# Vision tower: patch embedding, gated attention block and top-one routed experts

A Trainium2 kernel in raw Bass, and a series of changes to it. Each change is traced through the code, then its result is given.

The first phase walks eight groups of eight images through a three-stage software pipeline, so that one step works on the front part of one group, the attention of the group before it and the routing and shared expert of the one before that. It stores scaled rows and base rows in two DRAM buffers and keeps a one-hot routing table in `hot`. The second phase sorts rows into slots of 128 rows per expert, and for each slot the pool engine gathers rows, the tensor, scalar and vector engines compute the expert, and the pool engine scatters `rows` to `out`. Slot buffers such as `xg`, `bg`, `rows`, `take_i` and `put_i` have four columns, reused every four slots, and `banks[e]` alternates between two. Within a phase, every ordering across engines is a hand-written semaphore count, with initial credits on `s_xs_out` and `s_base_out` in the first phase and on `s_y`, `s_y_mm` and `s_stored` in the second.

## The inputs

The reference program's inputs, by name, type and shape:

~~~text
x: float32 [64, 3, 96, 96]
cls_tok: float32 [1, 1, 256]
L0_tok_W_lin: float32 [256, 768]
L0_tok_b_lin: float32 [256]
L0_tok_class_token: float32 [1, 1, 256]
L0_tok_position_embeddings: float32 [1, 37, 256]
L0_attn_W_up: float32 [256, 1024]
L0_attn_conv_w: float32 [4, 512]
L0_attn_conv_b: float32 [512]
L0_attn_Wq: float32 [128, 4, 4]
L0_attn_Wk: float32 [128, 4, 4]
L0_attn_Wv: float32 [128, 4, 4]
L0_attn_W_ig: float32 [1536, 4]
L0_attn_b_ig: float32 [4]
L0_attn_W_fg: float32 [1536, 4]
L0_attn_b_fg: float32 [4]
L0_attn_norm_w: float32 [512]
L0_attn_skip: float32 [512]
L0_attn_W_down: float32 [512, 256]
L0_ffn_gate_w: float32 [256, 32]
L0_ffn_shared_gate_w: float32 [256, 512]
L0_ffn_shared_up_w: float32 [256, 512]
L0_ffn_shared_down_w: float32 [512, 256]
L0_ffn_routed_gate_w: float32 [32, 256, 512]
L0_ffn_routed_up_w: float32 [32, 256, 512]
L0_ffn_routed_down_w: float32 [32, 512, 256]
~~~

## The kernel

This version passes the check below. Parts that the changes do not touch are left out, as marked.

~~~python
from contextlib import ExitStack
from collections import namedtuple
import numpy as np
import concourse.bass as bass
from concourse import mybir
B, C, HW, P = 64, 3, 96, 16
HP = HW // P
N = HP * HP
S = N + 2
F = C * P * P
D = 256
INNER, NH, PH, PD = 512, 4, 128, 4
TAPS = 4
I = 512
E = 32
T = B * S
GS = 8
G = B // GS
GT = GS * S
TS = 2
R = TS * S
NT = GS // TS
TILES = B // TS
KF, KD, KI = F // 128, D // 128, INNER // 128
SLOT = 128
SLOTS = (T + E * (SLOT - 1)) // SLOT
SLOTS += -SLOTS % 4
LEVELS = T // SLOT
WCOLS = 2 * KD * I + KI * D
MASKED = -1.0e30
NOWHERE = 1.0e6
Group = namedtuple("Group", "n p")
def groups_phase(nc, patches, w_lin, pos, cols, w_up, conv, chan, wq, wk, wv, wvt, w_gates, b_gates,
                 w_down, w_route, w_sgu, w_sd, xs_dram, base_dram, hot, banks):
    f32, bf16, u32 = mybir.dt.float32, mybir.dt.bfloat16, mybir.dt.uint32
    ALU, ACT, AX = mybir.AluOpType, mybir.ActivationFunctionType, mybir.AxisListType
    fb, ab, mb = banks[0:2], banks[2:6], banks[6:8]
    with ExitStack() as ctx:
        def sb(name, shape, dt=f32):
            return ctx.enter_context(nc.sbuf_tensor(name, shape, dt))
        def sem(name):
            return ctx.enter_context(nc.semaphore(name))
# ... lines 43 to 102 left out
        stats_h = sb("stats_h", [R, NT, NH, 6])
        mv_h = sb("mv_h", [R, NT, NH, 2])
        var_h = sb("var_h", [R, NT, NH])
        rstd_h = sb("rstd_h", [R, NT, NH])
        hst = sb("hst", [128, KI, GT])
        att_t = sb("att_t", [128, KD, GT])
        h2 = sb("h2", [R, 2, NT, D])
        stats2 = sb("stats2", [R, NT, 6])
        mv2 = sb("mv2", [R, NT, 2])
        rstd2 = sb("rstd2", [R, NT])
        xn2 = sb("xn2", [R, NT, D])
        xn2_t = sb("xn2_t", [128, KD, GT])
        logits = sb("logits", [R, NT, E])
        top = sb("top", [R, NT, 8])
        top_i = sb("top_i", [R, NT, 8], u32)
        top_f = sb("top_f", [R, NT])
        tanh_s = sb("tanh_s", [R, NT])
        score = sb("score", [R, NT])
        xs_rows = sb("xs_rows", [R, NT, D])
        tanh_g = sb("tanh_g", [128, 2, GT])
        silu_g = sb("silu_g", [128, 2, GT])
        act_t = sb("act_t", [128, KI, GT])
        ffn_t = sb("ffn_t", [128, KD, GT])
        base_rows = sb("base_rows", [R, NT, D])
        s_w_front = sem("s_w_front")
        s_w_att = sem("s_w_att")
        s_w_ffn = sem("s_w_ffn")
        s_passed = sem("s_passed")
        s_const = sem("s_const")
        s_prep_mm = sem("s_prep_mm")
        s_prep = sem("s_prep")
        s_patch = [sem(f"s_patch{i}") for i in range(2)]
        s_emb_mm = sem("s_emb_mm")
        s_ht = sem("s_ht")
        s_h_mm = sem("s_h_mm")
        s_hrows = sem("s_hrows")
        s_st1 = sem("s_st1")
        s_mv1 = sem("s_mv1")
        s_ve1 = sem("s_ve1")
        s_rstd1 = sem("s_rstd1")
        s_xn = sem("s_xn")
        s_xnt_mm = sem("s_xnt_mm")
        s_xnt = sem("s_xnt")
        s_up_mm = sem("s_up_mm")
        s_xm = sem("s_xm")
        s_tz = sem("s_tz")
        s_sz = sem("s_sz")
        s_conv = sem("s_conv")
        s_ty = sem("s_ty")
        s_xact = sem("s_xact")
        s_q_mm = sem("s_q_mm")
        s_q = sem("s_q")
        s_v_mm = sem("s_v_mm")
        s_v = sem("s_v")
        s_g_mm = sem("s_g_mm")
# ... lines 158 to 193 left out
        s_h2 = sem("s_h2")
        s_st2 = sem("s_st2")
        s_mv2 = sem("s_mv2")
        s_ve2 = sem("s_ve2")
        s_rstd2 = sem("s_rstd2")
        s_xn2 = sem("s_xn2")
        s_xn2t_mm = sem("s_xn2t_mm")
        s_xn2t = sem("s_xn2t")
        s_rt_mm = sem("s_rt_mm")
        s_lgt = sem("s_lgt")
        s_top = sem("s_top")
        s_topi = sem("s_topi")
        s_topf = sem("s_topf")
        s_hot = sem("s_hot")
        s_ts = sem("s_ts")
        s_score = sem("s_score")
        s_xs = sem("s_xs")
        s_xs_out = sem("s_xs_out")
        s_gu_mm = sem("s_gu_mm")
        s_tg = sem("s_tg")
        s_sg = sem("s_sg")
        s_act = sem("s_act")
        s_sd_mm = sem("s_sd_mm")
        s_ffn = sem("s_ffn")
        s_ft_mm = sem("s_ft_mm")
        s_base = sem("s_base")
        s_base_out = sem("s_base_out")
        def wait(eng, semaphore, value):
            if not isinstance(value, int) or value > 0:
                eng.wait_ge(semaphore, value)
        def wait_apart(eng, semaphore, value):
            eng.wait_ge(semaphore, value)
            if not isinstance(value, int):
                eng.sem_inc(s_passed, 1)
        def pipeline(eng, step):
            step(Group(0, 0), None, None)
            step(Group(1, 1), Group(0, 0), None)
            with eng.Fori(0, (G - 2) // 2) as j:
                step(Group(2 * j + 2, 0), Group(2 * j + 1, 1), Group(2 * j, 0))
                step(Group(2 * j + 3, 1), Group(2 * j + 2, 0), Group(2 * j + 1, 1))
            step(None, Group(G - 1, 1), Group(G - 2, 0))
            step(None, None, Group(G - 1, 1))
        with nc.Block() as block:
            @block.sync
            def _(sp):
                for dst, src in [(lin_w, w_lin), (pos_t, pos), (col_t, cols)]:
                    sp.dma_start(dst[:], src).then_inc(s_w_front, 16)
                def load_patches(f):
                    wait(sp, s_emb_mm, KD * (f.n - 1))
                    src = patches[bass.ds(f.n, 1)].rearrange("g p (k n) -> p (g k) n", k=KF)
                    sp.dma_start(patch[:, f.p], src).then_inc(s_patch[f.p], 16)
                load_patches(Group(0, 0))
                for dst, src in [(up_w, w_up), (conv_t, conv), (chan_t, chan)]:
                    sp.dma_start(dst[:], src).then_inc(s_w_front, 16)
                def step(f, a, m):
                    if f is not None and not (isinstance(f.n, int) and f.n == 0):
                        load_patches(f)
                    if m is not None:
                        sp.wait_ge(s_xs, NT * m.n + NT)
                        dst = xs_dram[bass.ds(m.n * GT, GT), :].rearrange("(j p) d -> p j d", p=R)
                        sp.dma_start(dst, xs_rows[:]).then_inc(s_xs_out, 16)
                        sp.wait_ge(s_base, 2 * m.n + 2)
                        dst = base_dram[bass.ds(m.n * GT, GT), :].rearrange("(j p) d -> p j d", p=R)
                        sp.dma_start(dst, base_rows[:]).then_inc(s_base_out, 16)
                pipeline(sp, step)
                sp.wait_ge(s_xs_out, 16 * G + 16)
                sp.wait_ge(s_base_out, 16 * G + 16)
            @block.gpsimd
            def _(pool):
                pool.sem_inc(s_xs_out, 16)
                pool.sem_inc(s_base_out, 16)
                pool.memset(ident[:], 0.0).then_inc(s_const, 1)
                pool.memset(tri[:], 1.0).then_inc(s_const, 1)
                pool.memset(mask[:], 0.0).then_inc(s_const, 1)
                pool.memset(ones[:], 1.0).then_inc(s_const, 1)
                pool.memset(minus_half[:], -0.5).then_inc(s_const, 1)
                pool.iota(iota_e[:], pattern=[[1, E]], base=0, channel_multiplier=0,
                          allow_small_or_imprecise_dtypes=True).then_inc(s_const, 1)
                pool.wait_ge(s_const, 6)
                pool.affine_select(out=ident[:], in_=ident[:], compare_op=ALU.not_equal, fill=1.0,
                                   base=0, pattern=[[-1, 128]], channel_multiplier=1).then_inc(s_const, 1)
                pool.affine_select(out=tri[:], in_=tri[:], compare_op=ALU.is_ge, fill=0.0,
                                   base=0, pattern=[[1, R]], channel_multiplier=-1).then_inc(s_const, 1)
                pool.affine_select(out=mask[:], in_=mask[:], compare_op=ALU.is_ge, fill=MASKED,
                                   base=0, pattern=[[-1, R]], channel_multiplier=1).then_inc(s_const, 1)
                pool.wait_ge(s_const, 9)
                pool.affine_select(out=tri[:, S:R], in_=tri[:, S:R], compare_op=ALU.is_ge, fill=0.0,
                                   base=-S, pattern=[[0, S]], channel_multiplier=1).then_inc(s_const, 1)
                pool.affine_select(out=mask[:, 0:S], in_=mask[:, 0:S], compare_op=ALU.is_ge, fill=MASKED,
                                   base=S - 1, pattern=[[0, S]], channel_multiplier=-1).then_inc(s_const, 1)
                def rstd1_of(f):
                    wait_apart(pool, s_mv1, NT * f.n + NT)
                    pool.tensor_scalar(rstd1[:], mv1[:, :, 1], 1e-5, None, ALU.add).then_inc(s_ve1, 1)
                    pool.wait_ge(s_ve1, f.n + 1)
                    pool.tensor_tensor(rstd1[:], rstd1[:], minus_half[:, 0:NT], ALU.pow).then_inc(s_rstd1, 1)
                def rstd2_of(m):
                    wait_apart(pool, s_mv2, NT * m.n + NT)
                    pool.tensor_scalar(rstd2[:], mv2[:, :, 1], 1e-5, None, ALU.add).then_inc(s_ve2, 1)
                    pool.wait_ge(s_ve2, m.n + 1)
                    pool.tensor_tensor(rstd2[:], rstd2[:], minus_half[:, 0:NT], ALU.pow).then_inc(s_rstd2, 1)
                def rstd_h_of(a):
                    pool.wait_ge(s_varh, a.n + 1)
                    pool.tensor_tensor(rstd_h[:].rearrange("p j h -> p (j h)"),
                                       var_h[:].rearrange("p j h -> p (j h)"),
                                       minus_half[:], ALU.pow).then_inc(s_rstdh, 1)
                def step(f, a, m):
                    if m is not None:
                        rstd2_of(m)
                    if f is not None:
                        rstd1_of(f)
                    if a is not None:
                        rstd_h_of(a)
                pipeline(pool, step)
            @block.scalar
            def _(act):
# ... lines 309 to 314 left out
                def copy(dst, src):
                    return act.activation(dst, src, ACT.Copy)
# ... lines 317 to 370 left out
                def tanh_score(m):
                    act.wait_ge(s_top, NT * m.n + NT)
                    act.activation(tanh_s[:], top[:, :, 0], ACT.Tanh, scale=0.5).then_inc(s_ts, 1)
                def tanh_g_of(m, k):
# ... lines 375 to 380 left out
                def step(f, a, m):
                    if a: q_of(a)
                    if m: xn2_t_of(m)
                    if f: h_rows_of(f)
                    if a: v_of(a)
                    if m: tanh_score(m)
                    if a: log_f(a)
                    if f: xn_t_of(f)
                    if m: tanh_g_of(m, 0)
                    if f: xm_of(f, 0)
                    if m: tanh_g_of(m, 1)
                    if f: xm_of(f, 1)
                    if m: tanh_g_of(m, 2)
                    if f: xm_of(f, 2)
                    if a: decay(a, 0)
                    if m: tanh_g_of(m, 3)
                    if f: xm_of(f, 3)
                    if a: decay(a, 1)
                    if f: tanh_y_of(f, 0)
                    if m: ffn_t_of(m)
                    if f: tanh_z_of(f, 0)
                    if a: decay(a, 2)
                    if f: tanh_z_of(f, 1)
                    if a: decay(a, 3)
                    if a:
                        exp_m_d(a)
                        for j in range(NT):
                            cw_t_of(a, j)
                    if f: tanh_z_of(f, 2)
                    if a:
                        o_of(a, 0)
                        o_of(a, 1)
                    if f: tanh_z_of(f, 3)
                    if a:
                        o_of(a, 2)
                        o_of(a, 3)
                    if f: tanh_y_of(f, 1)
                    if a: att_t_of(a)
                pipeline(act, step)
            @block.vector
            def _(dve):
# ... lines 422 to 552 left out
                def head_norm(a):
                    dve.wait_ge(s_rstdh, a.n + 1)
                    for j in range(NT):
                        for h in range(NH):
                            dve.tensor_scalar(o[:, j, h, :], o[:, j, h, :], mv_h[:, j, h, 0:1],
                                              rstd_h[:, j, h:h + 1], ALU.subtract, ALU.mult).then_inc(s_hn, 1)
                def state(a):
                    dve.wait_ge(s_skip, NH * a.n + NH)
                    for h in range(NH):
                        dve.wait_ge(s_hnt_mm, NH * a.n + h + 1)
                        dve.scalar_tensor_tensor(hst[:, h, :], ab[h][:, 0:GT], chan_t[:, h, 0:1], hst[:, h, :],
                                                 ALU.mult, ALU.add).then_inc(s_hmix, 1)
                        dve.wait_ge(s_hmix, NH * a.n + h + 1)
                        dve.tensor_tensor(hst[:, h, :], hst[:, h, :], silu_z[:, a.p, h, :],
                                          ALU.mult).then_inc(s_hst, 1)
                def h2_of(a):
                    for b in range(2):
                        dve.wait_ge(s_at_mm, 2 * a.n + b + 1)
                        dve.tensor_tensor(h2[:, a.p, 2 * b:2 * b + 2, :],
                                          ab[2 + b][0:R, :].rearrange("p (j d) -> p j d", j=2),
                                          h_rows[:, a.p, 2 * b:2 * b + 2, :], ALU.add).then_inc(s_h2, 1)
                def ln2_stats(m):
                    for j in range(NT):
                        if j % 2 == 0:
                            dve.wait_ge(s_h2, 2 * m.n + j // 2 + 1)
                        dve.bn_stats(stats2[:, j, :], h2[:, m.p, j, :]).then_inc(s_st2, 1)
                    for j in range(NT):
                        wait_apart(dve, s_st2, NT * m.n + j + 1)
                        dve.bn_aggr(mv2[:, j, :], stats2[:, j, :]).then_inc(s_mv2, 1)
                def xn2_of(m):
                    dve.wait_ge(s_rstd2, m.n + 1)
                    for j in range(NT):
                        dve.tensor_scalar(xn2[:, j, :], h2[:, m.p, j, :], mv2[:, j, 0:1], rstd2[:, j:j + 1],
                                          ALU.subtract, ALU.mult).then_inc(s_xn2, 1)
                def route(m):
                    dve.wait_ge(s_rt_mm, m.n + 1)
                    dve.tensor_copy(logits[:].rearrange("p j e -> p (j e)"), mb[0][0:R, 0:NT * E]).then_inc(s_lgt, 1)
                    wait_apart(dve, s_lgt, m.n + 1)
                    for j in range(NT):
                        dve.max(top[:, j, :], logits[:, j, :]).then_inc(s_top, 1)
                    for j in range(NT):
                        wait_apart(dve, s_top, NT * m.n + j + 1)
                        dve.max_index(top_i[:, j, :], top[:, j, :], logits[:, j, :]).then_inc(s_topi, 1)
                    dve.wait_ge(s_topi, NT * m.n + NT)
                    dve.tensor_copy(top_f[:], top_i[:, :, 0]).then_inc(s_topf, 1)
                    dve.wait_ge(s_topf, m.n + 1)
                    for j in range(NT):
                        dve.tensor_scalar(hot[:, bass.ds(NT * m.n + j, 1), :], iota_e[:].unsqueeze(1),
                                          top_f[:, j:j + 1], None, ALU.is_equal).then_inc(s_hot, 1)
                def score_rows(m):
                    dve.wait_ge(s_ts, m.n + 1)
                    dve.tensor_scalar(score[:], tanh_s[:], 1.0, 0.5, ALU.add, ALU.mult).then_inc(s_score, 1)
                    dve.wait_ge(s_score, m.n + 1)
                    dve.wait_ge(s_xs_out, 16 * m.n + 16)
                    for j in range(NT):
                        dve.tensor_scalar(xs_rows[:, j, :], xn2[:, j, :], score[:, j:j + 1], None,
                                          ALU.mult).then_inc(s_xs, 1)
                def expert_act(m, k):
                    dve.wait_ge(s_tg, KI * m.n + k + 1)
                    dve.scalar_tensor_tensor(silu_g[:, k % 2, :], tanh_g[:, k % 2, :], 1.0, mb[0][:, 0:GT],
                                             ALU.add, ALU.mult).then_inc(s_sg, 1)
                    dve.wait_ge(s_sg, KI * m.n + k + 1)
                    dve.wait_ge(s_gu_mm, 2 * KI * m.n + 2 * k + 2)
                    dve.tensor_tensor(act_t[:, k, :], silu_g[:, k % 2, :], mb[1][:, 0:GT], ALU.mult).then_inc(s_act, 1)
                def base_of(m):
                    dve.wait_ge(s_base_out, 16 * m.n + 16)
                    for b in range(2):
                        dve.wait_ge(s_ft_mm, 2 * m.n + b + 1)
                        dve.tensor_tensor(base_rows[:, 2 * b:2 * b + 2, :],
                                          mb[b][0:R, :].rearrange("p (j d) -> p j d", j=2),
                                          h2[:, m.p, 2 * b:2 * b + 2, :], ALU.add).then_inc(s_base, 1)
                def step(f, a, m):
                    if isinstance(f, Group) and isinstance(f.n, int) and f.n == 1:
                        merge_weights()
                    if m: ln2_stats(m)
                    if f: embed(f)
                    if m: xn2_of(m)
                    if f: ln1_stats(f)
                    if m: route(m)
                    if a: gates_of(a)
                    if f: xn_of(f)
                    if a: log_f(a)
                    if m: expert_act(m, 0)
                    if m: expert_act(m, 1)
                    if a:
                        a_of(a)
                        diag_of(a, 0)
                        diag_of(a, 1)
                    if m: expert_act(m, 2)
                    if f: conv_of(f, 0)
                    if a: decay(a, 0)
                    if m: expert_act(m, 3)
                    if a:
                        diag_of(a, 2)
                        decay(a, 1)
                        weigh(a, 0)
                    if f: x_act_of(f, 0)
                    if f: silu_z_of(f, 0)
                    if a:
                        diag_of(a, 3)
                        decay(a, 2)
                        weigh(a, 1)
                    if f: silu_z_of(f, 1)
                    if m:
                        base_of(m)
                        score_rows(m)
                    if a:
                        decay(a, 3)
                        norm_1(a)
                        weigh(a, 2)
                        weigh(a, 3)
                    if f: conv_of(f, 1)
                    if f: silu_z_of(f, 2)
                    if a:
                        norm_2(a)
                        head_stats(a, 0)
                        head_stats(a, 1)
                    if f: silu_z_of(f, 3)
                    if a:
                        head_stats(a, 2)
                        head_stats(a, 3)
                        head_var(a)
                        skip_of(a)
                    if f: x_act_of(f, 1)
                    if a:
                        head_norm(a)
                        state(a)
                        h2_of(a)
                pipeline(dve, step)
            @block.tensor
            def _(pe):
                pe.wait_ge(s_const, 11)
                pe.wait_ge(s_w_front, 6 * 16)
                pe.wait_ge(s_prep, 8)
# ... lines 687 to 746 left out
                def xm_tile(a, h, j):
                    return xm[:, a.p, h, TS * j:TS * j + TS, :].rearrange("p s t -> p (s t)")
# ... lines 749 to 813 left out
                def route(m):
                    pe.wait_ge(s_xn2t, KD * m.n + KD)
                    for j in range(NT):
                        for c in range(KD):
                            last = pe.matmul(mb[0][0:R, j * E:(j + 1) * E], xn2_t[:, c, j * R:(j + 1) * R],
                                             route_w[:, c], start=(c == 0), stop=(c == KD - 1))
                    last.then_inc(s_rt_mm, 1)
                def gate_up(m, k):
                    if k == 0:
                        pe.wait_ge(s_lgt, m.n + 1)
                    else:
                        pe.wait_ge(s_sg, KI * m.n + k)
# ... lines 826 to 843 left out
                def step(f, a, m):
                    if f is not None and isinstance(f.n, int) and f.n == 1:
                        merge_weights()
                    if f: embed(f)
                    if a: q_of(a)
                    if m: to_columns(mb, xn2, s_xn2, m.n, s_xn2t_mm)
                    if f: h_rows_of(f)
                    if a: v_of(a)
                    if m: route(m)
                    if a: gates_of(a)
                    if f: to_columns(fb, xn, s_xn, f.n, s_xnt_mm)
                    if m: gate_up(m, 0)
                    if f: up(f, 0)
                    if m: gate_up(m, 1)
                    if f: up(f, 1)
                    if a: f_sums(a)
                    if m: gate_up(m, 2)
                    if f: up(f, 2)
                    if a: scores(a, 0)
                    if m: gate_up(m, 3)
                    if f: up(f, 3)
                    if a: scores(a, 1)
                    if m: shared_down(m)
                    if f: up(f, 4)
                    if a: scores(a, 2)
                    if m: ffn_rows(m)
                    if f: up(f, 5)
                    if a: scores(a, 3)
                    if a:
                        for j in range(NT):
                            cw_t_of(a, j)
                    if f: up(f, 6)
                    if a:
                        heads(a, 0)
                        heads(a, 1)
                    if f: up(f, 7)
                    if a:
                        heads(a, 2)
                        heads(a, 3)
                        heads_t(a)
                        down(a)
                        att_rows(a)
                pipeline(pe, step)
def experts_phase(nc, w_exp, xs_dram, base_dram, out, hot, banks):
    f32, i32, u32, bf16 = (mybir.dt.float32, mybir.dt.int32, mybir.dt.uint32, mybir.dt.bfloat16)
    ALU, ACT, AX = mybir.AluOpType, mybir.ActivationFunctionType, mybir.AxisListType
    HALF = TILES // 2
    PART = 8
    with ExitStack() as ctx:
        def sb(name, shape, dt=f32):
            return ctx.enter_context(nc.sbuf_tensor(name, shape, dt))
        def sem(name):
            return ctx.enter_context(nc.semaphore(name))
# ... lines 897 to 923 left out
        empty = sb("empty", [128, SLOTS])
        take_f = sb("take_f", [128, SLOTS])
        put_f = sb("put_f", [128, SLOTS])
        take = sb("take", [128, SLOTS + 4], u32)
        put = sb("put", [128, SLOTS + 4], u32)
        wts = sb("wts", [128, 4, WCOLS])
        take_i = sb("take_i", [128, 4], u32)
        put_i = sb("put_i", [128, 4], u32)
        xg = sb("xg", [128, 4, D])
        bg = sb("bg", [128, 4, D])
        xg_t = sb("xg_t", [128, 2, KD, SLOT])
        tanh_e = sb("tanh_e", [128, 2, I])
        silu_e = sb("silu_e", [128, 2, I])
        act_e = sb("act_e", [128, 2, I])
        act_et = sb("act_et", [128, 2, KI, SLOT])
        rows = sb("rows", [128, 4, D])
        iota_s = sb("iota_s", [R, SLOTS])
        s_passed2 = sem("s_passed2")
        s_const2 = sem("s_const2")
        s_rank_mm = sem("s_rank_mm")
        s_tot_mm = sem("s_tot_mm")
        s_seq = sem("s_seq")
        s_table = sem("s_table")
        s_in = sem("s_in")
        s_list_mm = sem("s_list_mm")
        s_list = sem("s_list")
        s_wts = [sem(f"s_wts{i}") for i in range(4)]
        s_take = sem("s_take")
        s_put = sem("s_put")
        s_rows_in = [sem(f"s_rows_in{i}") for i in range(4)]
        s_xgt_mm = sem("s_xgt_mm")
        s_xgt = sem("s_xgt")
        s_ge_mm = sem("s_ge_mm")
        s_te = sem("s_te")
        s_se = sem("s_se")
        s_ae = sem("s_ae")
        s_aet_mm = sem("s_aet_mm")
        s_aet = sem("s_aet")
        s_y_mm = sem("s_y_mm")
        s_y = sem("s_y")
        s_out = sem("s_out")
        s_stored = sem("s_stored")
        CREDIT = 4
        def wait_apart(eng, semaphore, value):
            eng.wait_ge(semaphore, value)
            if not isinstance(value, int):
                eng.sem_inc(s_passed2, 1)
        def slots_in_use(eng):
            eng.wait_ge(s_table, 1)
            return eng.value_load(table[0:1, SLOTS:SLOTS + 1], min_val=1, max_val=SLOTS)
        def pairs(eng, pair):
            used = slots_in_use(eng)
            with eng.Fori(0, SLOTS // 4) as t:
                for first in (0, 2):
                    with eng.If(used > 4 * t + first):
                        pair(t, first)
        with nc.Block() as block:
            @block.sync
            def _(sp):
                used = slots_in_use(sp)
                with sp.Fori(0, SLOTS // 4) as t:
                    for i in range(4):
                        with sp.If(used > 4 * t + (i - i % 2)):
                            sp.wait_ge(s_y_mm, 4 * t + i + 1)
                            e = sp.value_load(table[0:1, bass.ds(4 * t + i, 1)], min_val=0, max_val=E - 1)
                            sp.dma_start(wts[:, i, :].rearrange("p (a n) -> p a n", a=1),
                                         w_exp[bass.ds(e, 1)].rearrange("e p n -> p e n")).then_inc(s_wts[i], 16)
            @block.gpsimd
            def _(pool):
                pool.memset(ident2[:], 0.0).then_inc(s_const2, 1)
                pool.memset(before[:], 1.0).then_inc(s_const2, 1)
                pool.wait_ge(s_const2, 2)
                pool.affine_select(out=before[:], in_=before[:], compare_op=ALU.is_ge, fill=0.0,
                                   base=-1, pattern=[[1, R]], channel_multiplier=-1).then_inc(s_const2, 1)
                pool.memset(ones_bf[:], 1.0).then_inc(s_const2, 1)
                pool.memset(restart[:], 1.0).then_inc(s_const2, 1)
                pool.wait_ge(s_const2, 5)
                pool.memset(restart[:, :, 0:1], 0.0).then_inc(s_const2, 1)
                pool.memset(ones_e[:], 1.0).then_inc(s_const2, 1)
                for dst, pattern, base, cm in [(levels, [[SLOT, LEVELS]], 0, 0), (iota_s, [[1, SLOTS]], 0, 0),
                                               (iota_r, [[1, SLOT]], 0, 0), (token1, [[R, TILES]], 1, 1)]:
                    pool.iota(dst[:], pattern=pattern, base=base, channel_multiplier=cm,
                              allow_small_or_imprecise_dtypes=True).then_inc(s_const2, 1)
                pool.affine_select(out=ident2[:], in_=ident2[:], compare_op=ALU.not_equal, fill=1.0,
                                   base=0, pattern=[[-1, 128]], channel_multiplier=1).then_inc(s_const2, 1)
                pool.sem_inc(s_stored, CREDIT)
                used = slots_in_use(pool)
                pool.wait_ge(s_list, 2)
                def gather(t, i):
                    k = 4 * t + i
                    pool.tensor_copy(take_i[:, i:i + 1], take[:, bass.ds(k, 1)]).then_inc(s_take, 1)
                    wait_apart(pool, s_take, k + 1)
                    pool.indirect_dma_start(xg[:, i, :], None, xs_dram,
                                            bass.IndirectOffsetOnAxis(ap=take_i[:, i:i + 1], axis=0)
                                            ).then_inc(s_rows_in[i], 16)
                    pool.indirect_dma_start(bg[:, i, :], None, base_dram,
                                            bass.IndirectOffsetOnAxis(ap=take_i[:, i:i + 1], axis=0)
                                            ).then_inc(s_rows_in[i], 16)
                def scatter(t, i):
                    k = 4 * t + i
                    pool.wait_ge(s_y, k + 3)
                    pool.tensor_copy(put_i[:, i:i + 1], put[:, bass.ds(k, 1)]).then_inc(s_put, 1)
                    wait_apart(pool, s_put, k + 1)
                    pool.indirect_dma_start(out, bass.IndirectOffsetOnAxis(ap=put_i[:, i:i + 1], axis=0),
                                            rows[:, i, :], None, bounds_check=T - 1,
                                            oob_is_err=False).then_inc(s_out, 16)
                def stored(t, i):
                    pool.wait_ge(s_out, 16 * (4 * t + i + 1))
                    pool.sem_inc(s_stored, 1)
                for i in range(2):
                    gather(0, i)
                with pool.Fori(0, SLOTS // 4) as t:
                    with pool.If(used > 4 * t + 2):
                        gather(t, 2)
                        gather(t, 3)
                    with pool.If(used > 4 * t):
                        scatter(t, 0)
                        stored(t, 0)
                        scatter(t, 1)
                    with pool.If(used > 4 * t + 4):
                        gather(t + 1, 0)
                        gather(t + 1, 1)
                    with pool.If(used > 4 * t):
                        stored(t, 1)
                    with pool.If(used > 4 * t + 2):
                        scatter(t, 2)
                        stored(t, 2)
                        scatter(t, 3)
                        stored(t, 3)
            @block.vector
            def _(dve):
                step = [0]
                def seq(op):
                    step[0] += 1
                    op.then_inc(s_seq, 1)
                    dve.wait_ge(s_seq, step[0])
                dve.sem_inc(s_y, 2)
                dve.wait_ge(s_const2, 12)
                dve.wait_ge(s_tot_mm, 1)
                for i in range(2):
                    op = dve.tensor_copy(total[:, :, i * HALF:(i + 1) * HALF],
                                         banks[2 + i][0:R, :].rearrange("p (t e) -> p e t", e=E))
                    op.then_inc(s_seq, 1)
                step[0] = 2
                dve.wait_ge(s_seq, 2)
                seq(dve.tensor_tensor_scan(upto[:].rearrange("p e t -> p (e t)"),
                                           restart[:].rearrange("p e t -> p (e t)"),
                                           total[:].rearrange("p e t -> p (e t)"), 0.0, ALU.mult, ALU.add))
                seq(dve.tensor_tensor(above[:], upto[:, :, TILES - 1:TILES].broadcast_to([R, E, LEVELS]),
                                      levels[:].unsqueeze(1).broadcast_to([R, E, LEVELS]), ALU.is_gt))
                seq(dve.tensor_reduce(n_slots[:], above[:], AX.X, ALU.add))
                seq(dve.tensor_tensor_scan(end_slot[:], ones_e[:], n_slots[:], 0.0, ALU.mult, ALU.add))
                seq(dve.tensor_tensor(ended[:], end_slot[:].unsqueeze(1).broadcast_to([R, SLOTS, E]),
                                      iota_s[:].unsqueeze(2).broadcast_to([R, SLOTS, E]), ALU.is_le))
                seq(dve.tensor_reduce(slot_e[:], ended[:], AX.X, ALU.add))
                seq(dve.tensor_scalar(table[:, 0:SLOTS], slot_e[:], float(E - 1), None, ALU.min))
# ... lines 1080 to 1099 left out
                    seq(dve.tensor_tensor(in_slot[:, part, :], iota_s[:].unsqueeze(1).broadcast_to([R, PART, SLOTS]),
                                          slot_f[:, part].unsqueeze(2).broadcast_to([R, PART, SLOTS]), ALU.is_equal))
                    seq(dve.tensor_tensor(in_slot[:, part, :], in_slot[:, part, :],
                                          token1[:, part].unsqueeze(2).broadcast_to([R, PART, SLOTS]), ALU.mult))
                    dve.tensor_tensor(in_row[:, part, :], iota_r[:].unsqueeze(1).broadcast_to([R, PART, SLOT]),
                                      row_f[:, part].unsqueeze(2).broadcast_to([R, PART, SLOT]),
                                      ALU.is_equal).then_inc(s_in, 1)
                dve.wait_ge(s_list_mm, 1)
                seq(dve.tensor_scalar(empty[:], banks[4][:, 0:SLOTS], 0.5, NOWHERE, ALU.is_lt, ALU.mult))
                seq(dve.tensor_scalar(take_f[:], banks[4][:, 0:SLOTS], -1.0, 0.0, ALU.add, ALU.max))
                seq(dve.tensor_tensor(put_f[:], take_f[:], empty[:], ALU.add))
                dve.tensor_copy(take[:, 0:SLOTS], take_f[:]).then_inc(s_list, 1)
                dve.tensor_copy(put[:, 0:SLOTS], put_f[:]).then_inc(s_list, 1)
                def pair(t, first):
                    for i in (first, first + 1):
                        k, e = 4 * t + i, i % 2
                        dve.wait_ge(s_te, k + 1)
                        dve.scalar_tensor_tensor(silu_e[:, e, :], tanh_e[:, e, :], 1.0, banks[2 + 2 * e][:, :],
                                                 ALU.add, ALU.mult).then_inc(s_se, 1)
                        dve.wait_ge(s_se, k + 1)
                        dve.wait_ge(s_ge_mm, 2 * k + 2)
                        dve.tensor_tensor(act_e[:, e, :], silu_e[:, e, :], banks[3 + 2 * e][:, :],
                                          ALU.mult).then_inc(s_ae, 1)
                    for i in (first, first + 1):
                        k, e = 4 * t + i, i % 2
                        dve.wait_ge(s_y_mm, k + 1 + CREDIT)
                        dve.wait_ge(s_rows_in[i], 32 * t + 32)
                        dve.wait_ge(s_stored, k + 1)
                        dve.scalar_tensor_tensor(rows[:, i, :], banks[e][:, 0:D], 0.5, bg[:, i, :],
                                                 ALU.mult, ALU.add).then_inc(s_y, 1)
                pairs(dve, pair)
            @block.scalar
            def _(act):
                def pair(t, first):
                    for i in (first, first + 1):
                        k, e = 4 * t + i, i % 2
                        act.wait_ge(s_xgt_mm, k + 1)
                        act.activation(xg_t[:, e].rearrange("p c n -> p (c n)"), banks[e][:, 0:D],
                                       ACT.Copy).then_inc(s_xgt, 1)
                        act.wait_ge(s_ge_mm, 2 * k + 1)
                        act.activation(tanh_e[:, e, :], banks[2 + 2 * e][:, :], ACT.Tanh, scale=0.5).then_inc(s_te, 1)
                    for i in (first, first + 1):
                        k, e = 4 * t + i, i % 2
                        act.wait_ge(s_aet_mm, k + 1)
                        act.activation(act_et[:, e].rearrange("p c n -> p (c n)"), banks[6 + e][:, :],
                                       ACT.Copy).then_inc(s_aet, 1)
                pairs(act, pair)
            @block.tensor
            def _(pe):
                pe.sem_inc(s_y_mm, CREDIT)
                pe.wait_ge(s_const2, 12)
                for i in range(2):
                    last = pe.matmul(banks[2 + i][0:R, :], ones_bf[:], hot[:, i * HALF:(i + 1) * HALF, :],
                                     start=True, stop=True)
                last.then_inc(s_tot_mm, 1)
                for i in range(2):
                    last = pe.matmul(banks[i][0:R, :], before[:], hot[:, i * HALF:(i + 1) * HALF, :],
                                     start=True, stop=True)
                last.then_inc(s_rank_mm, 1)
                for t in range(TILES):
                    if t % PART == 0:
                        pe.wait_ge(s_in, t // PART + 1)
                    last = pe.matmul(banks[4][:, 0:SLOTS], in_row[:, t, :], in_slot[:, t, :],
                                     start=(t == 0), stop=(t == TILES - 1))
                last.then_inc(s_list_mm, 1)
                pe.wait_ge(s_list, 2)
                def pair(t, first):
                    for i in (first, first + 1):
                        k, e = 4 * t + i, i % 2
                        pe.wait_ge(s_rows_in[i], 32 * t + 32)
                        pe.wait_ge(s_y, k + 1)
                        for c in range(KD):
                            last = pe.transpose(banks[e][:, c * 128:(c + 1) * 128],
                                                xg[:, i, c * 128:(c + 1) * 128], ident2[:])
                        last.then_inc(s_xgt_mm, 1)
                        pe.wait_ge(s_wts[i], 16 * t + 16)
                        pe.wait_ge(s_xgt, k + 1)
                        for u in range(2):
                            for c in range(KD):
                                at = (u * KD + c) * I
                                last = pe.matmul(banks[2 + 2 * e + u][:, :], xg_t[:, e, c, :], wts[:, i, at:at + I],
                                                 start=(c == 0), stop=(c == KD - 1))
                            last.then_inc(s_ge_mm, 1)
                    for i in (first, first + 1):
                        k, e = 4 * t + i, i % 2
                        pe.wait_ge(s_ae, k + 1)
                        for c in range(KI):
                            last = pe.transpose(banks[6 + e][:, c * 128:(c + 1) * 128],
                                                act_e[:, e, c * 128:(c + 1) * 128], ident2[:])
                        last.then_inc(s_aet_mm, 1)
                        pe.wait_ge(s_aet, k + 1)
                        for c in range(KI):
                            at = 2 * KD * I + c * D
                            last = pe.matmul(banks[e][:, 0:D], act_et[:, e, c, :], wts[:, i, at:at + D],
                                             start=(c == 0), stop=(c == KI - 1))
                        last.then_inc(s_y_mm, 1)
                pairs(pe, pair)
def vit_tower(nc, patches, w_lin, pos, cols, w_up, conv, chan, wq, wk, wv, wvt, w_gates, b_gates,
              w_down, w_route, w_sgu, w_sd, w_exp, out):
    xs_dram = nc.dram_tensor("xs_rows_dram", (T, D), mybir.dt.float32).ap()
    base_dram = nc.dram_tensor("base_rows_dram", (T, D), mybir.dt.float32).ap()
    with ExitStack() as ctx:
        hot = ctx.enter_context(nc.sbuf_tensor("hot", [R, TILES, E], mybir.dt.bfloat16))
        banks = [ctx.enter_context(nc.psum_tensor(f"bank{i}", [128, 512], mybir.dt.float32)) for i in range(8)]
# ... lines 1204 to 1212 left out
def _chunks(w):
    return w.reshape(-1, 128, w.shape[-1]).transpose(1, 0, 2)
def kernel(**inputs):
# ... lines 1216 to 1218 left out
    L = "L0_"
# ... lines 1220 to 1247 left out
    args = [nc.dram_tensor(k, v.shape, mybir.dt.from_np(v.dtype), kind="ExternalInput").ap()
            for k, v in laid.items()]
    out = nc.dram_tensor("out", (T, D), mybir.dt.float32, kind="ExternalOutput").ap()
# ... lines 1251 to 1254 left out
~~~

## The check

Each version is built for the chip and then run in the instruction-level simulator with its race detector on. The run must end, and the outputs must be finite and agree with the reference within bounds. A version can fail by a data race (a PSUM bank conflict among them), a semaphore race, a deadlock, NaN or inf, wrong values, a read of memory that it has not written, or a refusal by the build. The simulator fills memory that was never written with NaN and refuses most reads of bytes that still belong to an earlier tile.

## Change 1, to the kernel above

~~~diff
--- before.py
+++ after.py
@@ -577,7 +577,7 @@
                             dve.wait_ge(s_h2, 2 * m.n + j // 2 + 1)
                         dve.bn_stats(stats2[:, j, :], h2[:, m.p, j, :]).then_inc(s_st2, 1)
                     for j in range(NT):
-                        wait_apart(dve, s_st2, NT * m.n + j + 1)
+                        dve.wait_ge(s_st2, NT * m.n + j + 1)
                         dve.bn_aggr(mv2[:, j, :], stats2[:, j, :]).then_inc(s_mv2, 1)
                 def xn2_of(m):
                     dve.wait_ge(s_rstd2, m.n + 1)
@@ -587,11 +587,11 @@
                 def route(m):
                     dve.wait_ge(s_rt_mm, m.n + 1)
                     dve.tensor_copy(logits[:].rearrange("p j e -> p (j e)"), mb[0][0:R, 0:NT * E]).then_inc(s_lgt, 1)
-                    wait_apart(dve, s_lgt, m.n + 1)
+                    dve.wait_ge(s_lgt, m.n + 1)
                     for j in range(NT):
                         dve.max(top[:, j, :], logits[:, j, :]).then_inc(s_top, 1)
                     for j in range(NT):
-                        wait_apart(dve, s_top, NT * m.n + j + 1)
+                        dve.wait_ge(s_top, NT * m.n + j + 1)
                         dve.max_index(top_i[:, j, :], top[:, j, :], logits[:, j, :]).then_inc(s_topi, 1)
                     dve.wait_ge(s_topi, NT * m.n + NT)
                     dve.tensor_copy(top_f[:], top_i[:, :, 0]).then_inc(s_topf, 1)
@@ -1006,7 +1006,7 @@
                               allow_small_or_imprecise_dtypes=True).then_inc(s_const2, 1)
                 pool.affine_select(out=ident2[:], in_=ident2[:], compare_op=ALU.not_equal, fill=1.0,
                                    base=0, pattern=[[-1, 128]], channel_multiplier=1).then_inc(s_const2, 1)
-                pool.sem_inc(s_stored, CREDIT)
+                pool.sem_inc(s_stored, CREDIT - 1)
                 used = slots_in_use(pool)
                 pool.wait_ge(s_list, 2)
                 def gather(t, i):
@@ -1022,14 +1022,13 @@
                 def scatter(t, i):
                     k = 4 * t + i
                     pool.wait_ge(s_y, k + 3)
+                    pool.wait_ge(s_out, 16 * k)
+                    pool.sem_inc(s_stored, 1)
                     pool.tensor_copy(put_i[:, i:i + 1], put[:, bass.ds(k, 1)]).then_inc(s_put, 1)
                     wait_apart(pool, s_put, k + 1)
                     pool.indirect_dma_start(out, bass.IndirectOffsetOnAxis(ap=put_i[:, i:i + 1], axis=0),
                                             rows[:, i, :], None, bounds_check=T - 1,
                                             oob_is_err=False).then_inc(s_out, 16)
-                def stored(t, i):
-                    pool.wait_ge(s_out, 16 * (4 * t + i + 1))
-                    pool.sem_inc(s_stored, 1)
                 for i in range(2):
                     gather(0, i)
                 with pool.Fori(0, SLOTS // 4) as t:
@@ -1038,18 +1037,14 @@
                         gather(t, 3)
                     with pool.If(used > 4 * t):
                         scatter(t, 0)
-                        stored(t, 0)
                         scatter(t, 1)
                     with pool.If(used > 4 * t + 4):
                         gather(t + 1, 0)
                         gather(t + 1, 1)
-                    with pool.If(used > 4 * t):
-                        stored(t, 1)
                     with pool.If(used > 4 * t + 2):
                         scatter(t, 2)
-                        stored(t, 2)
                         scatter(t, 3)
-                        stored(t, 3)
+                pool.wait_ge(s_out, 16 * (used + used % 2))
             @block.vector
             def _(dve):
                 step = [0]
~~~

The change replaces three `wait_apart` calls on the vector engine by plain waits, drops `stored`, moves the wait on `s_out` and the increment of `s_stored` into `scatter` with a smaller initial credit, and adds a final wait. Two things are to be checked: whether `s_stored` admits a write to a `rows` slot only after that slot's previous scatter has landed, and whether the final `s_out` threshold equals the scatters issued.

`s_stored` starts at `CREDIT - 1`, which is 3, and `scatter` for slot `k` adds 1 only behind `pool.wait_ge(s_out, 16 * k)`. The vector engine writes `rows[:, i, :]` for slot `k` behind `dve.wait_ge(s_stored, k + 1)`, so it needs the increments of scatters 0 to `k - 3`. The last of these stands behind `s_out` at `16 * (k - 3)`, the full count of scatters 0 to `k - 4`. Each scatter is issued after that wait, so only one is in flight, and the Trainium skill's page "DMA: Bandwidth & Descriptors" takes the full count as data landed. Slot `k - 4` is the previous user of the column, so its read is over. Slots 0 to 2 live on the credit. The copy into `put_i` for slot `k` stands behind `s_out` at `16 * k`, so scatter `k - 4` has finished reading that column too.

`used > 4 * t` issues scatters 0 and 1 of an iteration, and `used > 4 * t + 2` issues 2 and 3. Their number is `used` rounded up to even, each adds 16, and `16 * (used + used % 2)` is that total. The plain waits on `s_st2`, `s_lgt` and `s_top` keep the thresholds they had.

Verdict: it passes the check.

Result: the version passed the check.

## Change 2, on top of change 1

~~~diff
--- before.py
+++ after.py
@@ -577,7 +577,7 @@
                             dve.wait_ge(s_h2, 2 * m.n + j // 2 + 1)
                         dve.bn_stats(stats2[:, j, :], h2[:, m.p, j, :]).then_inc(s_st2, 1)
                     for j in range(NT):
-                        dve.wait_ge(s_st2, NT * m.n + j + 1)
+                        wait_apart(dve, s_st2, NT * m.n + j + 1)
                         dve.bn_aggr(mv2[:, j, :], stats2[:, j, :]).then_inc(s_mv2, 1)
                 def xn2_of(m):
                     dve.wait_ge(s_rstd2, m.n + 1)
@@ -587,11 +587,11 @@
                 def route(m):
                     dve.wait_ge(s_rt_mm, m.n + 1)
                     dve.tensor_copy(logits[:].rearrange("p j e -> p (j e)"), mb[0][0:R, 0:NT * E]).then_inc(s_lgt, 1)
-                    dve.wait_ge(s_lgt, m.n + 1)
+                    wait_apart(dve, s_lgt, m.n + 1)
                     for j in range(NT):
                         dve.max(top[:, j, :], logits[:, j, :]).then_inc(s_top, 1)
                     for j in range(NT):
-                        dve.wait_ge(s_top, NT * m.n + j + 1)
+                        wait_apart(dve, s_top, NT * m.n + j + 1)
                         dve.max_index(top_i[:, j, :], top[:, j, :], logits[:, j, :]).then_inc(s_topi, 1)
                     dve.wait_ge(s_topi, NT * m.n + NT)
                     dve.tensor_copy(top_f[:], top_i[:, :, 0]).then_inc(s_topf, 1)
@@ -948,8 +948,7 @@
         s_list_mm = sem("s_list_mm")
         s_list = sem("s_list")
         s_wts = [sem(f"s_wts{i}") for i in range(4)]
-        s_take = sem("s_take")
-        s_put = sem("s_put")
+        s_idx = sem("s_idx")
         s_rows_in = [sem(f"s_rows_in{i}") for i in range(4)]
         s_xgt_mm = sem("s_xgt_mm")
         s_xgt = sem("s_xgt")
@@ -1011,21 +1010,21 @@
                 pool.wait_ge(s_list, 2)
                 def gather(t, i):
                     k = 4 * t + i
-                    pool.tensor_copy(take_i[:, i:i + 1], take[:, bass.ds(k, 1)]).then_inc(s_take, 1)
-                    wait_apart(pool, s_take, k + 1)
+                    pool.tensor_copy(take_i[:, i:i + 1], take[:, bass.ds(k, 1)]).then_inc(s_idx, 1)
+                    wait_apart(pool, s_idx, 2 * k + 1)
                     pool.indirect_dma_start(xg[:, i, :], None, xs_dram,
                                             bass.IndirectOffsetOnAxis(ap=take_i[:, i:i + 1], axis=0)
                                             ).then_inc(s_rows_in[i], 16)
                     pool.indirect_dma_start(bg[:, i, :], None, base_dram,
                                             bass.IndirectOffsetOnAxis(ap=take_i[:, i:i + 1], axis=0)
                                             ).then_inc(s_rows_in[i], 16)
+                    pool.tensor_copy(put_i[:, i:i + 1], put[:, bass.ds(k, 1)]).then_inc(s_idx, 1)
                 def scatter(t, i):
                     k = 4 * t + i
                     pool.wait_ge(s_y, k + 3)
+                    wait_apart(pool, s_idx, 2 * k + 2)
                     pool.wait_ge(s_out, 16 * k)
                     pool.sem_inc(s_stored, 1)
-                    pool.tensor_copy(put_i[:, i:i + 1], put[:, bass.ds(k, 1)]).then_inc(s_put, 1)
-                    wait_apart(pool, s_put, k + 1)
                     pool.indirect_dma_start(out, bass.IndirectOffsetOnAxis(ap=put_i[:, i:i + 1], axis=0),
                                             rows[:, i, :], None, bounds_check=T - 1,
                                             oob_is_err=False).then_inc(s_out, 16)
~~~

The change restores `wait_apart` in `ln2_stats` and `route`, counts both index copies on one semaphore `s_idx`, and moves the copy into `put_i` from `scatter` to `gather`. Two things are to be checked: whether the values `2 * k + 1` and `2 * k + 2` of `s_idx` each imply the copy they stand for, and whether each `put_i` column is rewritten only after the scatter reading it has completed.

`gather` runs in slot order on the pool queue: 0 and 1 before the loop, then 2 and 3, then 4 and 5. Each call raises `s_idx` first for `take_i` and then for `put_i`, so those copies are increments `2 * k + 1` and `2 * k + 2`. Every Q7 core takes its instructions first in, first out, so an earlier copy does not finish after a later one, and both values stand for their copies.

At `t` = 0 the order is `scatter(t, 0)`, `scatter(t, 1)`, `gather(t + 1, 0)`, `gather(t + 1, 1)`. Scatter 1 waits for `s_out` at 16 and starts a DMA that reads `put_i` column 1 and raises `s_out` to 32. Column 0 may be rewritten, since scatter 0 is behind the 16. The gather for slot 5 then copies into column 1, having waited only on `s_idx`, which counts copies. Nothing has waited for 32, so the copy races with scatter 1's read of its indices. Column 3 has the same fault between scatter 3 and the gather of slot 7, one iteration later.

Verdict: it fails with a data race.

Result: the version failed with a data race.

~~~text
RaceCondition: Single-core race (core 0)
WRITE(put_i) without proper synchronization with prior op READ(put_i) that updates s_out to 32, but this WRITE only waited on s_out >= 16.
Prior Instruction I-3927 :  PL DMACopy out=[dt.float32@out_set:[[256, 2432], [1, 256]]] in=[dt.float32@rows_set+256:[[1024, 128], [1, 256]], dt.uint32@put_i_set+1:[[4, 128], [1, 1]], R[Pool_val_2431_3925]] queue=qPoolDynamic mode=Copy oob_is_err=False cce_op=AluOpType.bypass single_packet=False ant_dge_precooked=False  update:S[s_out]+=16
Current Instruction I-3977 :  PL TensorCopy out=[dt.uint32@put_i_set+1:[[4, 128], [1, 1]]] in=[dt.uint32@put_set:R[Pool_tmp_3978][[56, 128], [1, 1]]]  update:S[s_idx]++1
~~~

## Change 3, on top of change 1

This one passes the check and is taken as given; later changes start from it.

~~~diff
--- before.py
+++ after.py
@@ -127,7 +127,6 @@
         s_w_front = sem("s_w_front")
         s_w_att = sem("s_w_att")
         s_w_ffn = sem("s_w_ffn")
-        s_passed = sem("s_passed")
         s_const = sem("s_const")
         s_prep_mm = sem("s_prep_mm")
         s_prep = sem("s_prep")
@@ -224,7 +223,7 @@
         def wait_apart(eng, semaphore, value):
             eng.wait_ge(semaphore, value)
             if not isinstance(value, int):
-                eng.sem_inc(s_passed, 1)
+                eng.wait_ge(s_const, 1)
         def pipeline(eng, step):
             step(Group(0, 0), None, None)
             step(Group(1, 1), Group(0, 0), None)
@@ -577,7 +576,7 @@
                             dve.wait_ge(s_h2, 2 * m.n + j // 2 + 1)
                         dve.bn_stats(stats2[:, j, :], h2[:, m.p, j, :]).then_inc(s_st2, 1)
                     for j in range(NT):
-                        dve.wait_ge(s_st2, NT * m.n + j + 1)
+                        wait_apart(dve, s_st2, NT * m.n + j + 1)
                         dve.bn_aggr(mv2[:, j, :], stats2[:, j, :]).then_inc(s_mv2, 1)
                 def xn2_of(m):
                     dve.wait_ge(s_rstd2, m.n + 1)
@@ -587,11 +586,11 @@
                 def route(m):
                     dve.wait_ge(s_rt_mm, m.n + 1)
                     dve.tensor_copy(logits[:].rearrange("p j e -> p (j e)"), mb[0][0:R, 0:NT * E]).then_inc(s_lgt, 1)
-                    dve.wait_ge(s_lgt, m.n + 1)
+                    wait_apart(dve, s_lgt, m.n + 1)
                     for j in range(NT):
                         dve.max(top[:, j, :], logits[:, j, :]).then_inc(s_top, 1)
                     for j in range(NT):
-                        dve.wait_ge(s_top, NT * m.n + j + 1)
+                        wait_apart(dve, s_top, NT * m.n + j + 1)
                         dve.max_index(top_i[:, j, :], top[:, j, :], logits[:, j, :]).then_inc(s_topi, 1)
                     dve.wait_ge(s_topi, NT * m.n + NT)
                     dve.tensor_copy(top_f[:], top_i[:, :, 0]).then_inc(s_topf, 1)
~~~

## Change 4, on top of change 3

~~~diff
--- before.py
+++ after.py
@@ -127,6 +127,7 @@
         s_w_front = sem("s_w_front")
         s_w_att = sem("s_w_att")
         s_w_ffn = sem("s_w_ffn")
+        s_passed = sem("s_passed")
         s_const = sem("s_const")
         s_prep_mm = sem("s_prep_mm")
         s_prep = sem("s_prep")
@@ -223,7 +224,7 @@
         def wait_apart(eng, semaphore, value):
             eng.wait_ge(semaphore, value)
             if not isinstance(value, int):
-                eng.wait_ge(s_const, 1)
+                eng.sem_inc(s_passed, 1)
         def pipeline(eng, step):
             step(Group(0, 0), None, None)
             step(Group(1, 1), Group(0, 0), None)
@@ -947,8 +948,7 @@
         s_list_mm = sem("s_list_mm")
         s_list = sem("s_list")
         s_wts = [sem(f"s_wts{i}") for i in range(4)]
-        s_take = sem("s_take")
-        s_put = sem("s_put")
+        s_idx = sem("s_idx")
         s_rows_in = [sem(f"s_rows_in{i}") for i in range(4)]
         s_xgt_mm = sem("s_xgt_mm")
         s_xgt = sem("s_xgt")
@@ -1010,24 +1010,27 @@
                 pool.wait_ge(s_list, 2)
                 def gather(t, i):
                     k = 4 * t + i
-                    pool.tensor_copy(take_i[:, i:i + 1], take[:, bass.ds(k, 1)]).then_inc(s_take, 1)
-                    wait_apart(pool, s_take, k + 1)
+                    pool.tensor_copy(take_i[:, i:i + 1], take[:, bass.ds(k, 1)]).then_inc(s_idx, 1)
+                    wait_apart(pool, s_idx, 2 * k + 1)
                     pool.indirect_dma_start(xg[:, i, :], None, xs_dram,
                                             bass.IndirectOffsetOnAxis(ap=take_i[:, i:i + 1], axis=0)
                                             ).then_inc(s_rows_in[i], 16)
                     pool.indirect_dma_start(bg[:, i, :], None, base_dram,
                                             bass.IndirectOffsetOnAxis(ap=take_i[:, i:i + 1], axis=0)
                                             ).then_inc(s_rows_in[i], 16)
+                    pool.tensor_copy(put_i[:, i:i + 1], put[:, bass.ds(k, 1)]).then_inc(s_idx, 1)
                 def scatter(t, i):
                     k = 4 * t + i
                     pool.wait_ge(s_y, k + 3)
+                    wait_apart(pool, s_idx, 2 * k + 2)
                     pool.wait_ge(s_out, 16 * k)
                     pool.sem_inc(s_stored, 1)
-                    pool.tensor_copy(put_i[:, i:i + 1], put[:, bass.ds(k, 1)]).then_inc(s_put, 1)
-                    wait_apart(pool, s_put, k + 1)
                     pool.indirect_dma_start(out, bass.IndirectOffsetOnAxis(ap=put_i[:, i:i + 1], axis=0),
                                             rows[:, i, :], None, bounds_check=T - 1,
                                             oob_is_err=False).then_inc(s_out, 16)
+                def stored(t, i):
+                    pool.wait_ge(s_out, 16 * (4 * t + i + 1))
+                    pool.sem_inc(s_stored, 1)
                 for i in range(2):
                     gather(0, i)
                 with pool.Fori(0, SLOTS // 4) as t:
@@ -1036,6 +1039,7 @@
                         gather(t, 3)
                     with pool.If(used > 4 * t):
                         scatter(t, 0)
+                        stored(t, 0)
                         scatter(t, 1)
                     with pool.If(used > 4 * t + 4):
                         gather(t + 1, 0)
~~~

The change restores `s_passed`, merges `s_take` and `s_put` into `s_idx`, copies `put_i` in `gather`, and calls a new `stored` after the first scatter of each iteration. Two things are to be checked: whether every `put_i` column stays unchanged until the scatter using it has completed, and whether the increments of `s_stored` admit a write to a `rows` slot only after that slot's earlier scatter has landed.

At `t` = 0 the pool queue runs `scatter(t, 0)`, `stored(t, 0)`, `scatter(t, 1)`, `gather(t + 1, 0)`, `gather(t + 1, 1)`. `stored(t, 0)` and scatter 1 both wait for `s_out` at 16, which is scatter 0. Scatter 1's DMA reads `put_i` column 1 and takes `s_out` to 32. The gather of slot 4 rewrites column 0, whose scatter has landed. The gather of slot 5 then copies into column 1 behind waits on `s_idx` alone, so the column can change while scatter 1 still reads it.

`s_stored` starts at 3. Scatter 0 makes it 4, `stored(t, 0)` makes it 5, and scatter 1 makes it 6 before its own DMA is issued. Slot 5 asks for `k + 1`, which is 6, so `s_stored` by itself does not hold the write to `rows[:, 1, :]` back until scatter 1 has landed. That write comes later: slot 5 also needs `s_rows_in[1]` at 64, so both DMAs of its gather must land and feed the whole expert, while the `put_i` copy stands directly behind those DMAs' issue. The race on `put_i` is met before that write.

Verdict: it fails with a data race.

Result: the version failed with a data race.

~~~text
RaceCondition: Single-core race (core 0)
WRITE(put_i) without proper synchronization with prior op READ(put_i) that updates s_out to 32, but this WRITE only waited on s_out >= 16.
Prior Instruction I-3929 :  PL DMACopy out=[dt.float32@out_set:[[256, 2432], [1, 256]]] in=[dt.float32@rows_set+256:[[1024, 128], [1, 256]], dt.uint32@put_i_set+1:[[4, 128], [1, 1]], R[Pool_val_2431_3927]] queue=qPoolDynamic mode=Copy oob_is_err=False cce_op=AluOpType.bypass single_packet=False ant_dge_precooked=False  update:S[s_out]+=16
Current Instruction I-3979 :  PL TensorCopy out=[dt.uint32@put_i_set+1:[[4, 128], [1, 1]]] in=[dt.uint32@put_set:R[Pool_tmp_3980][[56, 128], [1, 1]]]  update:S[s_idx]++1
~~~

## Change 5, on top of change 3

~~~diff
--- before.py
+++ after.py
@@ -127,6 +127,7 @@
         s_w_front = sem("s_w_front")
         s_w_att = sem("s_w_att")
         s_w_ffn = sem("s_w_ffn")
+        s_passed = sem("s_passed")
         s_const = sem("s_const")
         s_prep_mm = sem("s_prep_mm")
         s_prep = sem("s_prep")
@@ -223,7 +224,7 @@
         def wait_apart(eng, semaphore, value):
             eng.wait_ge(semaphore, value)
             if not isinstance(value, int):
-                eng.wait_ge(s_const, 1)
+                eng.sem_inc(s_passed, 1)
         def pipeline(eng, step):
             step(Group(0, 0), None, None)
             step(Group(1, 1), Group(0, 0), None)
@@ -947,8 +948,7 @@
         s_list_mm = sem("s_list_mm")
         s_list = sem("s_list")
         s_wts = [sem(f"s_wts{i}") for i in range(4)]
-        s_take = sem("s_take")
-        s_put = sem("s_put")
+        s_idx = sem("s_idx")
         s_rows_in = [sem(f"s_rows_in{i}") for i in range(4)]
         s_xgt_mm = sem("s_xgt_mm")
         s_xgt = sem("s_xgt")
@@ -961,7 +961,6 @@
         s_y_mm = sem("s_y_mm")
         s_y = sem("s_y")
         s_out = sem("s_out")
-        s_stored = sem("s_stored")
         CREDIT = 4
         def wait_apart(eng, semaphore, value):
             eng.wait_ge(semaphore, value)
@@ -1005,26 +1004,25 @@
                               allow_small_or_imprecise_dtypes=True).then_inc(s_const2, 1)
                 pool.affine_select(out=ident2[:], in_=ident2[:], compare_op=ALU.not_equal, fill=1.0,
                                    base=0, pattern=[[-1, 128]], channel_multiplier=1).then_inc(s_const2, 1)
-                pool.sem_inc(s_stored, CREDIT - 1)
+                pool.sem_inc(s_out, 16 * CREDIT)
                 used = slots_in_use(pool)
                 pool.wait_ge(s_list, 2)
                 def gather(t, i):
                     k = 4 * t + i
-                    pool.tensor_copy(take_i[:, i:i + 1], take[:, bass.ds(k, 1)]).then_inc(s_take, 1)
-                    wait_apart(pool, s_take, k + 1)
+                    pool.tensor_copy(take_i[:, i:i + 1], take[:, bass.ds(k, 1)]).then_inc(s_idx, 1)
+                    wait_apart(pool, s_idx, 2 * k + 1)
                     pool.indirect_dma_start(xg[:, i, :], None, xs_dram,
                                             bass.IndirectOffsetOnAxis(ap=take_i[:, i:i + 1], axis=0)
                                             ).then_inc(s_rows_in[i], 16)
                     pool.indirect_dma_start(bg[:, i, :], None, base_dram,
                                             bass.IndirectOffsetOnAxis(ap=take_i[:, i:i + 1], axis=0)
                                             ).then_inc(s_rows_in[i], 16)
+                    pool.tensor_copy(put_i[:, i:i + 1], put[:, bass.ds(k, 1)]).then_inc(s_idx, 1)
                 def scatter(t, i):
                     k = 4 * t + i
-                    pool.wait_ge(s_y, k + 3)
-                    pool.wait_ge(s_out, 16 * k)
-                    pool.sem_inc(s_stored, 1)
-                    pool.tensor_copy(put_i[:, i:i + 1], put[:, bass.ds(k, 1)]).then_inc(s_put, 1)
-                    wait_apart(pool, s_put, k + 1)
+                    pool.wait_ge(s_y, k + 1)
+                    wait_apart(pool, s_idx, 2 * k + 2)
+                    wait_apart(pool, s_out, 16 * (k + CREDIT))
                     pool.indirect_dma_start(out, bass.IndirectOffsetOnAxis(ap=put_i[:, i:i + 1], axis=0),
                                             rows[:, i, :], None, bounds_check=T - 1,
                                             oob_is_err=False).then_inc(s_out, 16)
@@ -1043,7 +1041,8 @@
                     with pool.If(used > 4 * t + 2):
                         scatter(t, 2)
                         scatter(t, 3)
-                pool.wait_ge(s_out, 16 * (used + used % 2))
+                pool.wait_ge(s_out, 16 * (used + CREDIT))
+                pool.wait_ge(s_out, 16 * CREDIT + 16 * (used + used % 2))
             @block.vector
             def _(dve):
                 step = [0]
@@ -1118,7 +1117,7 @@
                         k, e = 4 * t + i, i % 2
                         dve.wait_ge(s_y_mm, k + 1 + CREDIT)
                         dve.wait_ge(s_rows_in[i], 32 * t + 32)
-                        dve.wait_ge(s_stored, k + 1)
+                        dve.wait_ge(s_out, 16 * (k + 1))
                         dve.scalar_tensor_tensor(rows[:, i, :], banks[e][:, 0:D], 0.5, bg[:, i, :],
                                                  ALU.mult, ALU.add).then_inc(s_y, 1)
                 pairs(dve, pair)
@@ -1161,7 +1160,6 @@
                     for i in (first, first + 1):
                         k, e = 4 * t + i, i % 2
                         pe.wait_ge(s_rows_in[i], 32 * t + 32)
-                        pe.wait_ge(s_y, k + 1)
                         for c in range(KD):
                             last = pe.transpose(banks[e][:, c * 128:(c + 1) * 128],
                                                 xg[:, i, c * 128:(c + 1) * 128], ident2[:])
~~~

The change restores `s_passed`, merges the index semaphores into `s_idx`, copies `put_i` in `gather`, replaces `s_stored` by a primed `s_out`, lowers the `s_y` threshold in `scatter`, and removes the tensor engine's `s_y` wait. Two things are to be checked: whether `s_y` at `k + 1` implies that `rows[:, i, :]` is written, and whether transposes into `banks[e]` follow the vector engine's last read of it.

`dve.sem_inc(s_y, 2)` still primes `s_y` with 2, and the vector engine adds 1 per write of a `rows` column. `pool.wait_ge(s_y, k + 1)` therefore asks for `k - 1` writes: scatter 0 asks for 1 and scatter 1 for 2, both met by the credit. Scatter 0's other waits are `s_idx` at 2, from the pool engine's own copies, and `s_out` at 64, from `pool.sem_inc(s_out, 16 * CREDIT)`. So scatter 0 starts once the index copies are done, while slot 0's write still needs its gather, transposes, matmuls and activations. The DMA reads `rows[:, 0, :]` before any write, so it would store in `out` bytes that no write of `rows` produced, such as what a released buffer of the first phase left there.

The transposes of slot 2 overwrite `banks[0]`, which the vector engine reads for slot 0 behind `s_y_mm`. With `pe.wait_ge(s_y, k + 1)` gone, the tensor engine waits there only for `s_rows_in[2]`, so that read is unprotected too. It lies behind the last matmuls of slots 0 and 1, which scatter 0 does not await, so the read of `rows` is met first.

Verdict: it reads memory that it has not written, or goes out of bounds.

Result: the version read memory that it had not written, or went out of bounds.

~~~text
RuntimeError: Attempt to read data for sbuf tensor rows (id: 133) accessed memory that's potentially conflicting with
  - fsum (line 40, 
~~~
